# A change to a kernel

A Trainium2 kernel in raw Bass. Each change is traced through the code before it is run; then its result is given, and at the end why.

## The inputs

The reference program's inputs, by name, type and shape:

~~~text
x: float32 [3125, 64]
src: int32 [103125]
dst: int32 [103125]
edge_attr_8: float32 [103125, 8]
edge_type_16: int32 [103125]
L0_gnn_W1l: float32 [64, 64]
L0_gnn_b1l: float32 [64]
L0_gnn_W1r: float32 [64, 64]
L0_gnn_W2l: float32 [64, 64]
L0_gnn_b2l: float32 [64]
L0_gnn_W2r: float32 [64, 64]
L1_gnn_weight: float32 [16, 64, 64]
L2_gnn_W1: float32 [64, 64]
L2_gnn_a1s: float32 [64]
L2_gnn_a1d: float32 [64]
L2_gnn_b1: float32 [64]
L2_gnn_W2: float32 [64, 64]
L2_gnn_a2s: float32 [64]
L2_gnn_a2d: float32 [64]
L2_gnn_b2: float32 [64]
L2_gnn_W3: float32 [64, 64]
L2_gnn_a3s: float32 [64]
L2_gnn_a3d: float32 [64]
L2_gnn_b3: float32 [64]
L3_gnn_W_self1: float32 [64, 64]
L3_gnn_W_neigh1: float32 [64, 64]
L3_gnn_b1: float32 [64]
L3_gnn_gamma1: float32 [64]
L3_gnn_beta1: float32 [64]
L3_gnn_W_self2: float32 [64, 64]
L3_gnn_W_neigh2: float32 [64, 64]
L3_gnn_b2: float32 [64]
L3_gnn_gamma2: float32 [64]
L3_gnn_beta2: float32 [64]
~~~

## The kernel

This version passes the check below. Parts that the changes do not touch are left out, as marked.

~~~python
import concourse.bass as bass
from concourse import mybir
from contextlib import ExitStack
FP32 = mybir.dt.float32
FP16 = mybir.dt.float16
BF16 = mybir.dt.bfloat16
I32 = mybir.dt.int32
U32 = mybir.dt.uint32
ALU = mybir.AluOpType
ACT = mybir.ActivationFunctionType
AX = mybir.AxisListType
N = 3125
# ... lines 13 to 20 left out
GT = 4
# ... lines 22 to 24 left out
SIX = 6
G = -(-GB // SIX) * SIX
TURNS = G // SIX
assert GB % 2 == 0 and TURNS % 2 == 0
# ... lines 29 to 34 left out
FETCHED = {0: 0, 1: 1, 3: 2, 4: 3}
# ... lines 36 to 54 left out
def gnn(nc, x_in, dst_groups, src_groups, src_tiles, dst_tiles, type_tiles, mats_in, vecs_in, rel_in, out):
    ctx = ExitStack()
    with ctx:
        names = set()
        def sem(name, scope=None):
# ... lines 60 to 62 left out
        def sb(name, shape, dt, scope=None):
            return (scope or ctx).enter_context(nc.sbuf_tensor(name, shape, dt))
# ... lines 65 to 89 left out
        src_tab = sb("src_tab", [128, G * GT], mybir.dt.int16, edge_scope)
# ... lines 91 to 123 left out
        with block as block:
# ... lines 125 to 140 left out
            def _(pool):
# ... lines 142 to 151 left out
                pool.partition_all_reduce(gstat[:, 3, 1:2], gstat[:, 3, 0:1], 128,
                                          bass.bass_isa.ReduceOp.max).then_inc(s_spanall, 1)
# ... lines 154 to 163 left out
            def _(dve):
# ... lines 165 to 189 left out
                link(v.tensor_copy(src_tab[:, :], tf[:, 0, :]))
# ... lines 191 to 214 left out
        with nc.Fori(0, passes):
            with nc.Block() as block:
                @block.vector
                def _(dve):
# ... lines 219 to 229 left out
                    def one_hots(g, half):
                        for t in range(GT):
                            last = v.tensor_scalar(col_hot[:, half, t, :], iota_h[:, :], c_tab[:, bass.ds(g * GT + t, 1)],
                                                   None, ALU.is_equal)
                        for t in range(ACT_TILES, GT):
                            last = v.tensor_scalar(src_hot[:, half, t, :], iota_neg[:, :], lo_tab[:, bass.ds(g * GT + t, 1)],
# ... lines 236 to 239 left out
                    with dve.Fori(1, GB // 2) as i:
                        for half in range(2):
                            dve.wait_ge(s_outer, 2 * i + half - 1)
                            one_hots(2 * i + half, half)
# ... lines 244 to 246 left out
                def _(pool):
                    def add_window(g, half):
                        base = pool.value_load(base_row[0:1, bass.ds(g, 1)], min_val=0, max_val=N)
# ... lines 250 to 252 left out
                        win = adj[:, :, bass.ds(base, W)]
                        pool.tensor_tensor(win, win, window[:, half, :].rearrange("p (t w) -> p t w", w=W), ALU.add).then_inc(s_added, 1)
# ... lines 255 to 257 left out
                    with pool.Fori(1, GB // 2) as i:
                        for half in range(2):
                            add_window(2 * i + half, half)
                    pool.wait_ge(s_added, GB)
                @block.scalar
                def _(act):
                    def one_hots(g, half):
                        for t in range(ACT_TILES):
                            last = act.activation(square[:, half, t, :], iota_h[:, 0:128], ACT.Square,
                                                  bias=lo_tab[:, bass.ds(g * GT + t, 1)])
                        last.then_inc(s_sq, 1)
                    def relus(g, half):
                        act.wait_ge(s_sq, g + 1)
                        act.activation(src_hot[:, half, 0:ACT_TILES, :], square[:, half, :, :], ACT.Relu, bias=1.0,
                                       scale=-2.0).then_inc(s_src, 1)
                    def copy_window(g, half, first):
# ... lines 274 to 276 left out
                        act.activation(window[:, half, :], psum[0:P, half, 0:W * NT], ACT.Copy).then_inc(s_window, 1)
# ... lines 278 to 281 left out
                    def groups(i, first):
                        for half in range(2):
                            g = 2 * i + half
                            act.wait_ge(s_src, g - 1)
                            one_hots(g, half)
                            copy_window(g - 2, half, first)
                            relus(g, half)
                    groups(1, True)
                    with act.Fori(2, GB // 2) as i:
# ... lines 291 to 294 left out
                def _(pe):
                    def group(g, half):
                        pe.wait_ge(s_hot, g + 1)
                        pe.wait_ge(s_src, g + 1)
                        for t in range(GT):
                            last = pe.matmul(psum[0:P, half, 0:W * NT], src_hot[:, half, t, 0:P], col_hot[:, half, t, :],
# ... lines 301 to 304 left out
                    with pe.Fori(1, GB // 2) as i:
# ... lines 306 to 315 left out
        def layer_norm_relu(tag, h, tmp, loops=None, dmas=()):
            s_c, s_var, s_std = sem(tag + "_ln_chain"), sem(tag + "_ln_var"), sem(tag + "_ln_std")
            with nc.Block() as block:
# ... lines 319 to 325 left out
                if loops is not None:
                    s_loops = sem(tag + "_self_loops")
                    @block.gpsimd
                    def _(pool):
                        flat = adj[:, :, :].rearrange("p t n -> p (t n)")
                        for lo, hi in ((0, TAIL), (TAIL, NT)):
                            if lo == TAIL:
                                pool.wait_ge(s_reload, 16)
                            with pool.Fori(lo, hi) as t:
                                own = flat[:, bass.ds(t * (AW + P), P)]
# ... lines 336 to 354 left out
        def sage_layer(tag, h, hT, agg, parts, scale, z, bias, w_agg, w_self, mean, after_chunk=None, column_sums=False):
            s_scaled, s_high, s_split, s_t, s_tc, s_agg, s_aggc, s_z, s_zc, s_c = (sem(f"{tag}_{n}") for n in (
                "features_scaled", "high_parts_ready", "parts_ready", "transposed", "transpose_copied", "aggregated", "aggregate_copied", "projected",
                "projection_read", "sage_chain"))
            blocks = lambda half: psum[:, 2 * half:2 * half + 2, :].rearrange("p a b -> p (a b)")\
                .rearrange("p (t q) -> p t q", q=128)
            with nc.Block() as block:
                @block.vector
                def _(dve):
                    v = nc.vector
                    link = Chain(dve, s_c)
                    for c in range(NC):
                        tiles = slice(c * TC, (c + 1) * TC)
# ... lines 368 to 377 left out
                    for c in range(NC):
                        dve.wait_ge(s_z, c + 1)
# ... lines 380 to 388 left out
                        if after_chunk is not None:
                            dve.wait_ge(s_zc, c + 1)
                            after_chunk(link, slice(c * TC, (c + 1) * TC))
                    dve.wait_ge(s_zc, NC)
                @block.scalar
                def _(act):
                    for c in range(NC):
                        tiles = slice(c * TC, (c + 1) * TC)
                        if scale is None:
                            act.activation(parts[:, tiles, 0:D], h[:, tiles, :], ACT.Copy).then_inc(s_high, 1)
                        else:
                            act.wait_ge(s_scaled, c + 1)
                            act.activation(parts[:, tiles, 0:D], z[:, tiles, :], ACT.Copy,
                                           scale=1.0 / LO_SCALE).then_inc(s_high, 1)
                    for c in range(NC):
                        act.wait_ge(s_agg, c + 1)
                        if c >= 2:
                            act.wait_ge(s_z, c - 1)
                        act.activation(agg[:, c % 2, :].rearrange("p (t q) -> p t q", q=P),
                                       blocks(c % 2)[:, 0:TC, 0:P], ACT.Copy).then_inc(s_aggc, 1)
                        act.wait_ge(s_t, c + 1)
                        act.activation(hT[:, c % 2, :].rearrange("p (t q) -> p t q", q=P),
                                       blocks(3)[0:D, 0:TC, 0:P], ACT.Copy).then_inc(s_tc, 1)
                @block.tensor
                def _(pe):
# ... lines 414 to 432 left out
                    def project(c):
# ... lines 434 to 437 left out
                        for t in range(TC):
                            node = slice(t * P, (t + 1) * P)
                            cols = slice(t * D, (t + 1) * D)
                            pe.matmul(psum[0:P, 4, cols], agg[:, c % 2, node], w_agg, start=True, stop=mean)
                            last = pe.matmul(psum[0:P, 5 if mean else 4, cols], hT[:, c % 2, node], w_self,
                                             start=mean, stop=True)
                        last.then_inc(s_z, 1)
# ... lines 445 to 456 left out
                            sums_over_nodes(c - 2)
                        if c >= 1:
                            project(c - 1)
                    if column_sums:
                        sums_over_nodes(NC - 1)
        adj_saved = nc.dram_tensor("adj_saved", [P, (NT - TAIL) * AW], FP16, kind="Internal").ap()
        adj_tail = adj[:, TAIL:NT, :].rearrange("p t n -> p (t n)")
        s_spill, s_reload = sem("adj_tail_saved"), sem("adj_tail_back")
        s_wscale = sem("weights_scaled")
        with nc.Block() as block:
            @block.sync
            def _(sp):
                sp.dma_start(adj_saved, adj_tail).then_inc(s_spill, 16)
            @block.scalar
            def _(act):
                for name in ("L0_W1l", "L0_W2l", "S_neigh1"):
                    w = mats[D:2 * D, MATS.index(name), :]
                    act.activation(w, w, ACT.Copy, scale=1.0 / LO_SCALE).then_inc(s_wscale, 1)
                act.wait_ge(s_wscale, 3)
        with ExitStack() as scope:
            h = sb("l0_h", [P, NT, D], FP32, scope)
            z = sb("l0_z", [P, NT, D], FP32, scope)
            hT = sb("l0_hT", [D, 2, CW], FP32, scope)
            agg = sb("l0_agg", [128, 2, CW], FP32, scope)
            parts = sb("l0_parts", [P, NT, 2 * D], FP16, scope)
            layer_norm_relu("l0", h[:, :, :], z[:, :, :])
            def relu_and_squares(link, tiles):
                v, zc, hc = nc.vector, z[:, tiles, :], h[:, tiles, :]
                link(v.tensor_scalar(zc, zc, 0.0, None, ALU.max))
                link(v.tensor_tensor(hc, zc, zc, ALU.mult))
                link(v.tensor_reduce(stat[:, 0, tiles], hc, AX.X, ALU.add))
            sage_layer("l0a", h[:, :, :], hT, agg, parts, None, z[:, :, :], vec0("L0_b1"), mat("L0_W1l", 128),
                       mat("L0_W1r"), False, after_chunk=relu_and_squares)
            s_c, s_nrm = sem("l0_norm_chain"), sem("l0_norm")
            with nc.Block() as block:
                @block.vector
                def _(dve):
                    v = nc.vector
                    link = Chain(dve, s_c)
                    dve.wait_ge(s_nrm, 1)
                    link(v.tensor_scalar(stat[:, 1, :], stat[:, 1, :], 1e-12, None, ALU.max))
                    link(v.reciprocal(stat[:, 2, :], stat[:, 1, :]))
                    link(v.tensor_tensor(h[:, :, :], z[:, :, :], over_features(stat[:, 2, :]), ALU.mult))
                @block.scalar
                def _(act):
                    act.activation(stat[:, 1, :], stat[:, 0, :], ACT.Sqrt).then_inc(s_nrm, 1)
            sage_layer("l0b", h[:, :, :], hT, agg, parts, None, z[:, :, :], vec0("L0_b2"), mat("L0_W2l", 128),
                       mat("L0_W2r"), False)
            add_residual(nc, sem("l0_residual"), x_sb, z)
        x_saved = nc.dram_tensor("x_saved", [P, NT * D], FP32, kind="Internal").ap()
        x_flat = x_sb[:, :, :].rearrange("p t d -> p (t d)")
        h_parts = x_flat.bitcast(FP16).rearrange("p (t d) -> p t d", d=2 * D)
        table = nc.dram_tensor("h_table", [N, 2 * D], FP16, kind="Internal").ap()
        with ExitStack() as scope:
            h = sb("l1_h", [P, NT, D], FP32, scope)
            tmp = sb("l1_tmp", [P, NT, D], FP32, scope)
            layer_norm_relu("l1", h[:, :, :], tmp[:, :, :], dmas=[(x_saved, x_flat)])
            s_hs, s_table, s_hp, s_lp = (sem("l1_" + n) for n in ("h_scaled", "table_stored", "high_parts", "low_parts"))
            cut = 112
            rows = table.rearrange("(t p) d -> p t d", p=P)
            with nc.Block() as block:
                @block.vector
                def _(dve):
                    nc.vector.tensor_scalar(tmp[:, :, :], h[:, :, :], LO_SCALE, None, ALU.mult).then_inc(s_hs, 1)
                    dve.wait_ge(s_hp, 1)
                    dve.wait_ge(s_hs, 1)
                    nc.vector.scalar_tensor_tensor(h_parts[:, :, D:2 * D], h_parts[:, :, 0:D], -LO_SCALE, tmp[:, :, :],
                                                   ALU.mult, ALU.add).then_inc(s_lp, 1)
                    dve.wait_ge(s_lp, 1)
                @block.scalar
                def _(act):
                    act.activation(h_parts[:, :, 0:D], h[:, :, :], ACT.Copy).then_inc(s_hp, 1)
                @block.sync
                def _(sp):
                    sp.wait_ge(s_lp, 1)
                    sp.dma_start(rows[0:cut], h_parts[0:cut, :, :]).then_inc(s_table, 16)
                    sp.dma_start(rows[cut:P], h_parts[cut:P, :, :]).then_inc(s_table, 16)
                    sp.wait_ge(s_table, 32)
                    sp.wait_ge(s_spill, 16)
        with ExitStack() as scope:
# ... lines 537 to 543 stand in the diff
            ident16 = sb("l1_ident16", [128, 128], FP16, scope)
            zs = sb("l1_z", [2 * D, R, SIX, W], FP32, scope)
            col_tab = sb("l1_col_tab", [128, G * GT], FP32, scope)
            free = adj_all[:, TAIL:NT, :].rearrange("p t n -> p (t n)")
            place = 0
            def carve(count):
                nonlocal place
                place += count
                assert place <= (NT - TAIL) * AW
                return free[:, place - count:place]
            select = carve(SELECTS * 2 * GE).rearrange("p (s e) -> p s e", s=SELECTS)
            key_row = carve(2 * 2 * GE)
            got = carve(4 * GT * 2 * D).rearrange("p (g t d) -> p g t d", g=4, t=GT)
            hot_space = carve(3 * GT * RW)
            hot = hot_space.bitcast(BF16).rearrange("p (s t w) -> p s t w", s=3, t=GT)
            dw_tab = hot_space.bitcast(FP32)[:, 0:G * GT]
            ri = zs[:, 0:4, :, :].rearrange("p r a w -> p (r a w)").bitcast(I32)[:, 0:RW]
            rf = sb("l1_iota", [128, RW], FP16, scope)
            s_iw, s_ic, s_rel, s_relc, s_az, s_pz = (sem("l1_" + n) for n in (
                "iota", "init_chain", "weights_in", "weights_scaled", "zeroed_by_act", "zeroed_by_pool"))
            with nc.Block() as block:
                @block.sync
                def _(sp):
                    sp.dma_start(rel[0:D, :, :], rel_in).then_inc(s_rel, 16)
                    sp.dma_start(rel[D:2 * D, :, :], rel_in).then_inc(s_rel, 16)
                @block.scalar
                def _(act):
                    act.memzero(aggT[:, AW // 3:2 * (AW // 3)]).then_inc(s_az, 1)
                    act.wait_ge(s_az, 1)
                    act.wait_ge(s_rel, 32)
                    act.activation(rel[D:2 * D, :, :], rel[D:2 * D, :, :], ACT.Copy, scale=1.0 / LO_SCALE).then_inc(s_relc, 1)
                    act.wait_ge(s_relc, 1)
                @block.gpsimd
                def _(pool):
                    pool.iota(ri, pattern=[[1, RW]], base=0, channel_multiplier=0).then_inc(s_iw, 1)
                    pool.memset(aggT[:, 2 * (AW // 3):], 0.0).then_inc(s_pz, 1)
                    pool.wait_ge(s_pz, 1)
                @block.vector
                def _(dve):
                    v = nc.vector
                    link = Chain(dve, s_ic)
                    link(v.memset(aggT[:, 0:AW // 3], 0.0))
                    link(v.memset(pass_off[:, :], 0.0))
                    link(v.tensor_copy(ident16[:, :], ident[:, :]))
                    dve.wait_ge(s_iw, 1)
                    link(v.tensor_copy(rf[:, :], ri))
            s_gc, s_ix0, s_ix, s_tick, s_hot, s_asq, s_ahot, s_z, s_zs, s_sum, s_added, s_sel, s_selmm, s_picked, s_pT, s_turned = (
                sem("l1_" + n, scope) for n in (
                    "pass_chain", "first_indices", "indices_ready", "wait_carrier", "hot_ready", "first_squares", "first_hot_ready",
                    "z_in_psum", "z_copied", "summed", "window_added", "select_ready", "select_used", "picked_copied",
                    "picked_T_copied", "picked_turned"))
            s_got = [sem(f"l1_gathered{k}", scope) for k in range(4)]
            s_first = [sem(f"l1_first_rows{k}", scope) for k in range(2)]
# ... lines 597 to 602 stand in the diff
                with nc.Block() as block:
                    @block.sync
                    def _(sp):
                        def keys(j, half):
                            rows = key_table[bass.ds(SIX * j + SIX + 4, 2), :].rearrange("(o g) e -> o (g e)", o=1)
                            sp.dma_start(key_row[0:P, half * 2 * GE:(half + 1) * 2 * GE], rows.to_broadcast([P, 2 * GE]))\
                                .then_inc(s_key, 16)
                        keys(0, 0)
                        sp.wait_ge(s_key, 16)
                        keys(1, 1)
                        with sp.Fori(1, TURNS // 2 - 1) as q:
                            for half in range(2):
                                sp.wait_ge(s_sel, NT * (2 * q - 1 + half) + 1)
                                keys(2 * q + half, half)
                        sp.wait_ge(s_sel, NT * (TURNS - 3) + 1)
                        keys(TURNS - 2, 0)
                    @block.gpsimd
                    def _(pool):
                        def gather(to, index, done):
                            for t in range(GT):
                                pool.indirect_dma_start(
# ... lines 624 to 647 stand in the diff
                            slot = pos % 3
                            act.activation(hot[:, slot, 0, :], rf[:, :], ACT.Square, scale=-1.0,
                                           bias=col_tab[:, bass.ds(j * (SIX * GT) + OFFSETS[pos] * GT, 1)]).then_inc(s_asq, 1)
                        def relu(j, pos):
                            slot = pos % 3
# ... lines 653 to 662 stand in the diff
                                act.activation(picked_T[:, k, :], psum[:, 3 + k, :], ACT.Copy).then_inc(s_pT, 1)
                        def picked_out(j):
                            for k in range(2):
                                act.wait_ge(s_turned, 2 * (j - 1) + k + 1)
                                act.activation(pair_pick[:, k, :, :].rearrange("p t d -> p (t d)"),
                                               psum[:, 5 + k, :], ACT.Copy).then_inc(s_picked, 1)
                        def z_out(j, pos):
                            act.wait_ge(s_z, SIX * j + pos + 1)
                            if pos == 0 and not static(j, 0):
# ... lines 672 to 678 stand in the diff
                                if pos == 1 and not static(j, 0):
                                    picked_out(j)
                                later = (j, pos + 2) if pos + 2 < SIX else (j + 1, pos + 2 - SIX)
# ... lines 682 to 699 stand in the diff
                            n = SIX * j + pos
                            slot, bank = pos % 3, pos % 2
                            pe.wait_ge(s_hot, n + 1)
                            pe.wait_ge(s_ahot, n + 1)
                            if pos in FETCHED:
                                pe.wait_ge(s_got[FETCHED[pos]], 16 * GT * (j + 1))
                                rows = got[:, FETCHED[pos], :, :]
                            else:
                                if static(j, 0):
                                    pe.wait_ge(s_first[PICKED[pos]], 16 * GT)
                                else:
                                    pe.wait_ge(s_picked, 2 * (j - 1) + PICKED[pos] + 1)
                                rows = pair_pick[:, PICKED[pos], :, :]
                            if not (static(j, 0) and pos < 2):
                                pe.wait_ge(s_zs, n - 1)
                            for t in range(GT):
                                last = pe.matmul(psum[:, bank, 0:RW], rows[:, t, :], hot[:, slot, t, :],
                                                 start=(t == 0), stop=(t == GT - 1))
                            last.then_inc(s_z, 1)
                        def outputs(j):
                            pe.wait_ge(s_zs, SIX * j + SIX)
                            if not static(j, 0):
                                pe.wait_ge(s_added, SIX * j)
                            for r in range(R):
                                last = pe.matmul(psum[0:D, 2, 0:SIX * W], rel[:, r, :],
                                                 zs[:, r, :, :].rearrange("p a w -> p (a w)"), start=(r == 0),
                                                 stop=(r == R - 1))
                            last.then_inc(s_sum, 1)
                        def pick(j, lo, hi):
                            for k in range(lo, hi):
                                if k % 2 == 0:
                                    pe.wait_ge(s_sel, NT * j + min(k + 2, NT))
                                for t in range(2):
                                    last = pe.matmul(psum[:, 3 + t, :], h_parts[:, k, :],
                                                     select[0:P, k % SELECTS, t * GE:(t + 1) * GE],
                                                     start=(k == 0), stop=(k == NT - 1), skip_group_check=True)
                                last.then_inc(s_selmm, 1)
                        def turned(j):
                            for k in range(2):
                                pe.wait_ge(s_pT, 2 * (j - 1) + k + 1)
                                for t in range(GT):
                                    edge = slice(t * ET, (t + 1) * ET)
                                    last = pe.matmul(psum[:, 5 + k, edge], picked_T[:, k, edge], ident16[:, :],
                                                     start=True, stop=True)
                                last.then_inc(s_turned, 1)
                        def turn(j):
                            for pos, lo, hi in ((0, 0, 4), (1, 4, 8), (2, 8, 12), (3, 12, 18), (4, 18, 22), (5, 22, NT)):
                                z(j, pos)
                                if pos == 0 and not static(j, 0):
                                    turned(j)
                                if not static(j, LAST):
                                    pick(j, lo, hi)
                            outputs(j)
                        turn(0)
                        with nc.Fori(1, LAST, engines=[ENG.PE], head_slot={ENG.PE: 0}) as j:
                            turn(j)
                        turn(LAST)
                    @block.vector
                    def _(dve):
                        v = nc.vector
                        link = Chain(dve, s_gc)
                        def hots(j, pos):
                            n = SIX * j + pos
                            if not (isinstance(j, int) and n < 3):
                                dve.wait_ge(s_z, n - 2)
                            for t in range(1, GT):
                                last = v.tensor_scalar(hot[:, pos % 3, t, :], rf[:, :],
                                                       col_tab[:, bass.ds(j * (SIX * GT) + OFFSETS[pos] * GT + t, 1)],
                                                       None, ALU.is_equal)
                            last.then_inc(s_hot, 1)
                        def selects(j, lo, hi):
                            if static(j, LAST):
                                return
                            for k in range(lo, hi):
                                if k % 2 == 0 and not (static(j, 0) and k < 4):
                                    dve.wait_ge(s_selmm, NT * j + min(k + 2, NT) - SELECTS)
                                keys = key_row[0:P, bass.ds((j % 2) * (2 * GE), 2 * GE)]
                                v.tensor_scalar(select[0:P, k % SELECTS, :], keys, node_key[:, k:k + 1],
                                                None, ALU.is_equal).then_inc(s_sel, 1)
                        def base_of(j, pos):
                            return dve.value_load(base_row[0:1, bass.ds(SIX * j + OFFSETS[pos], 1)], min_val=0, max_val=N)
                        def add_window(j, pos, base):
                            if pos == 0:
                                dve.wait_ge(s_sum, j + 1)
                            if not static(SIX * j + pos, 0):
                                dve.wait_ge(s_added, SIX * j + pos)
                            win = aggT[:, bass.ds(base, W)]
                            v.tensor_tensor(win, win, psum[0:D, 2, pos * W:(pos + 1) * W], ALU.add).then_inc(s_added, 1)
                        def turn(j):
                            if not static(j, LAST):
                                dve.wait_ge(s_key, 16 * (j + 1))
                            selects(j, 0, 4)
                            hots(j, 1)
                            selects(j, 4, 8)
                            hots(j, 2)
                            for pos in range(SIX):
                                if not static(j, 0):
                                    base = base_of(j - 1, pos)
                                selects(j, 8 + pos, 9 + pos)
                                if not static(j, 0):
                                    add_window(j - 1, pos, base)
                                if pos == 3:
                                    hots(j, 3)
                            selects(j, 14, 18)
                            hots(j, 4)
                            selects(j, 18, 22)
                            hots(j, 5)
                            selects(j, 22, NT)
                            if not static(j, LAST):
                                hots(j + 1, 0)
# ... lines 810 to 817 left out
                        turn(0)
                        with nc.Fori(1, LAST, engines=[ENG.DVE], head_slot={ENG.DVE: 0}) as j:
                            turn(j)
                        turn(LAST)
                        for pos in range(SIX):
                            add_window(LAST, pos, base_of(LAST, pos))
# ... lines 824 to 828 left out
                for s in (s_gc, s_ix0, s_ix, s_tick, s_hot, s_asq, s_ahot, s_z, s_zs, s_sum, s_added, s_sel, s_selmm, s_picked,
                          s_pT, s_turned, *s_got, *s_first, s_key):
# ... lines 831 to 833 left out
            with nc.Block() as block:
# ... lines 835 to 848 left out
                def _(dve):
                    dve.wait_ge(s_xb, 16)
                    for c in range(NC):
                        dve.wait_ge(s_t, c + 1)
                        tiles = slice(c * TC, (c + 1) * TC)
# ... lines 854 to 896 left out
        with ExitStack() as scope:
# ... lines 898 to 905 left out
            def batch_norm_lrelu(tag, gamma, beta, scale_next=False):
# ... lines 907 to 910 left out
                with nc.Block() as block:
# ... lines 912 to 927 left out
                    def _(dve):
# ... lines 929 to 936 left out
                        for c in range(NC):
                            tiles = slice(c * TC, (c + 1) * TC)
# ... lines 939 to 971 left out
def gat_layer(nc, sem, b):
# ... lines 973 to 982 left out
    with nc.Block() as block:
# ... lines 984 to 1003 left out
        def _(act):
            for c in range(NC):
# ... lines 1006 to 1008 left out
                act.activation(tiled(hT[:, c % 2, :]), blocks(2 * (c % 2))[0:D, 0:TC, 0:P], ACT.Copy).then_inc(s_tc, 1)
        @block.gpsimd
        def _(pool):
            pool.wait_ge(s_ext, 1)
            pool.partition_all_reduce(ext[0:P, 2:4], ext[0:P, 0:2], P, bass.bass_isa.ReduceOp.max).then_inc(s_ext2, 1)
        @block.vector
        def _(dve):
# ... lines 1016 to 1018 left out
            for c in range(NC):
                tiles = slice(c * TC, (c + 1) * TC)
# ... lines 1021 to 1041 left out
    def max_step(dve, k, out, dst):
        if isinstance(k, int) and k == 0:
            return nc.vector.tensor_scalar(out, adj[:, 0, dst], a_unit[:, 0:1], None, ALU.min)
        return nc.vector.scalar_tensor_tensor(out, adj[:, bass.ds(k, 1), dst].rearrange("p a q -> p (a q)"),
                                              a_unit[:, bass.ds(k, 1)], out, ALU.min, ALU.max)
    def shifts(link, first, count):
        tiles = slice(first * TC, (first + count) * TC)
# ... lines 1049 to 1057 left out
    with nc.Block() as block:
        @block.vector
        def _(dve):
            v = nc.vector
            both = slice(0, 2 * CW)
            max_step(dve, 0, mx, both).then_inc(s_m, 1)
            with dve.Fori(1, NT) as k:
# ... lines 1065 to 1090 left out
        def _(pe):
# ... lines 1092 to 1094 left out
            def degrees(k):
                for t in range(NT):
                    last = pe.matmul(psum[0:P, 7, t:t + 1], adj[:, bass.ds(k, 1), t * P:(t + 1) * P]
# ... lines 1098 to 1102 left out
            with pe.Fori(first + 1, last_k) as k:
# ... lines 1104 to 1115 left out
        def _(act):
            act.wait_ge(s_rt, 1)
            act.activation(rT, psum[0:4 * TC, 6, 0:P], ACT.Copy).then_inc(s_rtc, 1)
# ... lines 1119 to 1135 left out
    def turn(slots, c, i, s):
        return sum(len(slots(a)) for a in range(c)) * (NT // RING) + i * len(slots(c)) + slots(c).index(s) + 1
    with nc.Block() as block:
# ... lines 1139 to 1149 left out
        def _(dve):
            v = nc.vector
            link = Chain(dve, s_nc)
            def exponent(c, k, s):
# ... lines 1154 to 1156 left out
                v.scalar_tensor_tensor(ring[:, s, :], rrow[:, c % 2, 1, :], k_s[:, bass.ds(k, 1)], rrow[:, c % 2, 0, :],
                                       ALU.add, ALU.max).then_inc(s_pre, 1)
            def weight(c, i, s):
# ... lines 1160 to 1163 left out
                v.scalar_tensor_tensor(ring[:, s, :], ring[:, s, :], 2.0, adj[:, bass.ds(k, 1), c * CW:(c + 1) * CW]
                                       .rearrange("p a q -> p (a q)"), ALU.min, ALU.mult).then_inc(s_w, 1)
            def next_max(c, k):
# ... lines 1167 to 1172 left out
                half = c % 2
                max_step(dve, k, mx[:, half * CW:(half + 1) * CW], slice((c + 2) * CW, (c + 3) * CW)).then_inc(s_next, 1)
            def turns(c, lo, hi):
                with dve.Fori(lo, hi) as i:
# ... lines 1177 to 1203 left out
        def _(pool):
            for c in range(NC):
                def mask(k, s):
                    pool.wait_ge(s_exp, c * NT + k + 1)
                    pool.tensor_tensor(ring[:, s, :], ring[:, s, :], adj[:, bass.ds(k, 1), c * CW:(c + 1) * CW]
                                       .rearrange("p a q -> p (a q)"), ALU.mult).then_inc(s_wp, 1)
                with pool.Fori(0, NT // RING) as i:
# ... lines 1211 to 1213 left out
        def _(act):
            def exp(c, i, s):
                k = i * RING + s
                act.wait_ge(s_pre, c * NT + k + 1)
                if s in pool_slots(c):
                    act.activation(ring[:, s, :], ring[:, s, :], ACT.Relu, scale=-1.0,
                                   bias=neg_a_s[:, bass.ds(k, 1)]).then_inc(s_bound, 1)
                    act.wait_ge(s_bound, turn(pool_slots, c, i, s))
                    act.activation(ring[:, s, :], ring[:, s, :], ACT.Exp, scale=-1.0).then_inc(s_exp, 1)
                else:
                    act.activation(ring[:, s, :], ring[:, s, :], ACT.Exp, bias=a_s[:, bass.ds(k, 1)]).then_inc(s_exp, 1)
            def sums_out(c):
                act.wait_ge(s_mm, (c + 1) * NT)
                act.activation(tiled(oT[:, :]), blocks(2 * (c % 2))[0:D + 1, 0:TC, 0:P], ACT.Copy).then_inc(s_oT, 1)
            def sums_in(c):
                act.wait_ge(s_ot, c + 1)
                act.activation(o_all[:, c * TC:(c + 1) * TC, :],
                               psum[0:P, 6, 0:TC * (D + 1)].rearrange("p (t d) -> p t d", d=D + 1), ACT.Copy).then_inc(s_oc, 1)
            def turns(c, lo, hi):
                with act.Fori(lo, hi) as i:
                    for s in range(RING):
                        exp(c, i, s)
            for c in range(NC):
# ... lines 1237 to 1245 left out
                if 2 <= c + 1 < NC:
# ... lines 1247 to 1249 left out
                    act.activation(rT[0:2 * TC, :], psum[0:2 * TC, 7, 0:P], ACT.Copy).then_inc(s_nrc, 1)
# ... lines 1251 to 1255 left out
        def _(pe):
            def product(c, k):
                i, s = divmod(k, RING)
                if s in pool_slots(c):
                    pe.wait_ge(s_wp, turn(pool_slots, c, i, s))
                else:
                    pe.wait_ge(s_w, turn(dve_slots, c, i, s))
# ... lines 1263 to 1276 left out
            for c in range(NC):
                if c >= 2:
                    pe.wait_ge(s_oT, c - 1)
                for k in range(NT):
                    product(c, k)
                    if 2 <= c + 1 < NC and k == RING - 1:
                        pe.wait_ge(s_next, c * NT)
                        half = (c + 1) % 2
                        for t in range(TC):
                            last = pe.transpose(blocks(4)[0:P, t, 0:P], mx[:, half * CW + t * P:half * CW + (t + 1) * P],
# ... lines 1287 to 1320 left out
def kernel(**inputs):
# ... lines 1322 to 1324 left out
    a = {k: np.asarray(v) for k, v in inputs.items()}
# ... lines 1326 to 1350 left out
    arrays = {"in_" + k: np.ascontiguousarray(v) for k, v in arrays.items()}
    nc = bacc.Bacc("TRN2", target_bir_lowering=False, num_devices=1)
    args = [nc.dram_tensor(k, v.shape, mybir.dt.from_np(v.dtype), kind="ExternalInput").ap() for k, v in arrays.items()]
# ... lines 1354 to 1357 left out
~~~

## The check

Each version is built for the chip and then run in the instruction-level simulator with its race detector on. The run must end, and the outputs must be finite and agree with the reference within bounds. A version can fail by a data race, a semaphore race, a deadlock, NaN or inf, wrong values, a read of memory that it has not written, or a refusal by the build. The simulator fills memory that was never written with NaN and refuses most reads of bytes that still belong to an earlier tile.

## Change 1, to the kernel above

~~~diff
--- before.py
+++ after.py
@@ -537,7 +537,7 @@
             RW = R * W
             aggT = sb("l1_aggT", [D, AW], FP32, scope)
             rel = sb("l1_rel", [2 * D, R, D], FP32, scope)
-            idx = sb("l1_idx", [128, 4 * GT], U32, scope)
+            idx = sb("l1_idx", [128, 2, 4 * GT], U32, scope)
             idx_first = sb("l1_idx_first", [128, 2 * GT], U32, scope)
             pair_pick = sb("l1_picked", [128, 2, GT, 2 * D], FP16, scope)
             picked_T = sb("l1_picked_T", [2 * D, 2, GE], FP16, scope)
@@ -597,6 +597,7 @@
             s_key = sem("l1_keys_in", scope)
             ENG = mybir.EngineType
             LAST = TURNS - 1
+            FREED = {k: pos + 1 for pos, k in FETCHED.items()}
             def static(j, value):
                 return isinstance(j, int) and j == value
             with nc.Fori(0, passes):
@@ -624,24 +625,27 @@
                                     out=to[:, t, :], out_offset=None, in_=table[:, :],
                                     in_offset=bass.IndirectOffsetOnAxis(ap=index[:, t:t + 1], axis=0),
                                 ).then_inc(done, 16)
-                        def fetch(j):
-                            for half in range(2):
-                                pool.wait_ge(s_ix, 2 * j + half - 1)
+                        def fetch(j, half):
+                            pool.wait_ge(s_ix, j)
+                            for k in range(4):
+                                pool.wait_ge(s_z, SIX * (j - 1) + FREED[k])
                                 pool.sem_inc(s_tick, 1)
-                                for k in (2 * half, 2 * half + 1):
-                                    gather(got[:, k, :, :], idx[:, k * GT:(k + 1) * GT], s_got[k])
-                        pool.tensor_copy(idx[:, :], src_tab[:, 0:4 * GT]).then_inc(s_ix0, 1)
+                                gather(got[:, k, :, :], idx[:, half, k * GT:(k + 1) * GT], s_got[k])
+                        pool.tensor_copy(idx[:, 0, :], src_tab[:, 0:4 * GT]).then_inc(s_ix0, 1)
                         pool.tensor_copy(idx_first[:, :], src_tab[:, 4 * GT:6 * GT]).then_inc(s_ix0, 1)
+                        pool.tensor_copy(idx[:, 1, :], src_tab[:, SIX * GT:(SIX + 4) * GT]).then_inc(s_ix, 1)
                         pool.wait_ge(s_ix0, 2)
                         pool.sem_inc(s_tick, 1)
                         for k in range(2):
-                            gather(got[:, k, :, :], idx[:, k * GT:(k + 1) * GT], s_got[k])
+                            gather(got[:, k, :, :], idx[:, 0, k * GT:(k + 1) * GT], s_got[k])
                         gather(pair_pick[:, 0, :, :], idx_first[:, 0:GT], s_first[0])
                         for k in range(2, 4):
-                            gather(got[:, k, :, :], idx[:, k * GT:(k + 1) * GT], s_got[k])
+                            gather(got[:, k, :, :], idx[:, 0, k * GT:(k + 1) * GT], s_got[k])
                         gather(pair_pick[:, 1, :, :], idx_first[:, GT:2 * GT], s_first[1])
-                        with nc.Fori(1, TURNS, engines=[ENG.Pool], head_slot={ENG.Pool: 0}) as j:
-                            fetch(j)
+                        with nc.Fori(0, TURNS // 2 - 1, engines=[ENG.Pool], head_slot={ENG.Pool: 0}) as q:
+                            fetch(2 * q + 1, 1)
+                            fetch(2 * q + 2, 0)
+                        fetch(LAST, 1)
                     @block.scalar
                     def _(act):
                         def square(j, pos):
@@ -653,10 +657,10 @@
                             act.wait_ge(s_asq, SIX * j + pos + 1)
                             act.activation(hot[:, slot, 0, :], hot[:, slot, 0, :], ACT.Relu, scale=-2.0, bias=1.0)\
                                .then_inc(s_ahot, 1)
-                        def indices(j, half):
-                            cols = slice(half * 2 * GT, (half + 1) * 2 * GT)
-                            act.activation(idx[:, cols], src_tab[:, bass.ds((j + 1) * (SIX * GT) + half * 2 * GT, 2 * GT)],
-                                           ACT.Copy).then_inc(s_ix, 1)
+                        idx_flat = idx[:, :, :].rearrange("p h c -> p (h c)")
+                        def indices(j):
+                            act.activation(idx_flat[:, bass.ds((j % 2) * (4 * GT), 4 * GT)],
+                                           src_tab[:, bass.ds((j + 2) * (SIX * GT), 4 * GT)], ACT.Copy).then_inc(s_ix, 1)
                         def picked_T_out(j):
                             act.wait_ge(s_selmm, NT * j)
                             for k in range(2):
@@ -672,7 +676,7 @@
                                 act.wait_ge(s_sum, j)
                             act.activation(zs[:, :, pos, :], psum[:, pos % 2, 0:RW].rearrange("p (r w) -> p r w", w=W),
                                            ACT.Copy).then_inc(s_zs, 1)
-                        def turn(j):
+                        def turn(j, indexed):
                             for pos in range(SIX):
                                 if pos == 0 and not static(j, 0):
                                     picked_T_out(j)
@@ -682,18 +686,19 @@
                                 if not (static(j, LAST) and pos + 2 >= SIX):
                                     square(*later)
                                 z_out(j, pos)
-                                if pos in (1, 4) and not static(j, LAST):
-                                    indices(j, 0 if pos == 1 else 1)
+                                if pos == 4 and indexed:
+                                    indices(j)
                                 if not (static(j, LAST) and pos + 2 >= SIX):
                                     relu(*later)
                         act.wait_ge(s_gc, 7)
                         for pos in range(2):
                             square(0, pos)
                             relu(0, pos)
-                        turn(0)
-                        with nc.Fori(1, LAST, engines=[ENG.Activation], head_slot={ENG.Activation: 0}) as j:
-                            turn(j)
-                        turn(LAST)
+                        turn(0, True)
+                        with nc.Fori(1, LAST - 1, engines=[ENG.Activation], head_slot={ENG.Activation: 0}) as j:
+                            turn(j, True)
+                        turn(LAST - 1, False)
+                        turn(LAST, False)
                     @block.tensor
                     def _(pe):
                         def z(j, pos):
~~~

### Trace

1. Hunks in order.
 - `idx` becomes `[128, 2, 4 * GT]` U32.
 - `FREED = {k: pos + 1 ...}` is new: {0: 1, 1: 2, 2: 4, 3: 5}.
 - Pool: `fetch(j, half)` waits on `s_ix` once and on `s_z` per k, increments `s_tick`, and gathers into `got[:, k]` from `idx[:, half]`. A third `pool.tensor_copy` fills `idx[:, 1, :]` and increments `s_ix`. The prologue gathers use half 0. The loop is unrolled by two, with `fetch(LAST, 1)` after it.
 - ACT: `indices(j)` writes half `j % 2` for turn j + 2 and increments `s_ix`.
 - ACT: `turn(j, indexed)` calls `indices` at pos 4 only. `turn(LAST - 1, False)` is peeled off.

2. Space and shapes. With GT = 4, `idx` goes from 64 to 128 bytes per partition. The growth is small and the total cannot be formed. `idx[:, half, k * GT:(k + 1) * GT]` drops the integer dimension, as `to[:, t, :]` relies on for `got[:, k, :, :]`, so `index[:, t:t + 1]` is `[128, 1]`. `idx_flat` merges two adjacent dimensions, and its highest element is 4·GT + 4·GT = 32, the row length.

3. Operand legality. The third Pool copy reads int16 `src_tab` in SBUF and writes U32 SBUF, with no PSUM operand. ACT reads int16 and writes U32 at an offset of 0 or 16 elements, a multiple of four bytes. The expression `(j % 2) * ...` inside `bass.ds` has the form that the DVE's `key_row` line uses with its own loop variable.

4. Do the columns of `src_tab` stay in range? `indices(j)` reads (j + 2)·24 to (j + 2)·24 + 16. It is called for j = 0 and for j = 1 to LAST − 2, so the last target turn is LAST. That ends at LAST·24 + 16, below G·GT = TURNS·24. Turn 1 has its columns 24 to 40 copied by Pool. Turn 0 has columns 0 to 16 and `idx_first` has 16 to 24. Every turn has one writer.

5. Parity in the Pool loop. q = 0 gives fetch(1, 1) and fetch(2, 0). The last q is TURNS/2 − 2, giving fetch(TURNS − 3, 1) and fetch(TURNS − 2, 0). Then comes fetch(LAST, 1). TURNS is even by the assert, so LAST is odd and half 1 agrees. `indices(j)` puts turn j + 2 in half j % 2, the same parity.

6. Is `got[k]` overwritten while PE still reads it? `z(j, pos)` ends with `last.then_inc(s_z, 1)`, bringing `s_z` to 6j + pos + 1. Fetch(1) waits for 1, 2, 4 and 5, which are groups 0, 1, 3 and 4 of turn 0, exactly those that read `got[0]` to `got[3]` by `FETCHED`. A middle trip, fetch(8), waits for 43, 44, 46 and 47, which are turn 7's. The Trainium skill's page on TensorE says that matmuls complete in program order, so the increment on the last matmul covers the group.

7. Do two batches share `s_got[k]` in flight? PE waits `16 * GT * (j + 1)` before the group whose `s_z` releases the next batch. The earlier four gathers are therefore complete, and the count cannot be filled by a later batch.

8. Is an index half overwritten while a gather still reads it? `indices(j)` follows `z_out(j, 4)`, which waits `s_z` >= 6j + 5. That needs groups 0, 1, 3 and 4 of turn j, hence all four `s_got` counts. All gathers that read half j % 2 have landed. ACT's write of half 0 at turn 0 is safe, and so is its write of half 1 at turn 1 against the gathers of fetch(1).

9. Cycles. Fetch(1) needs `s_z` >= 5, and turn 0's gathers precede it on Pool. PE at (1, 0) needs `s_got[0]` >= 128, released at `s_z` >= 1. Fetch(2) needs `s_ix` >= 2, from `indices(0)` after turn 0's group 4, plus `s_z` >= 7 from turn 1, which fetch(1) feeds. At the end, fetch(LAST) needs `s_ix` >= LAST: one from Pool, and LAST − 1 from ACT at j = 0 to LAST − 2. The total equals LAST. No cycle appears.

10. The peeled ACT turn. `turn(LAST - 1, False)` still does `square`, `z_out` and `relu` with `later` reaching (LAST, 0) and (LAST, 1). `turn(LAST, False)` skips its last two. The counts of `s_asq`, `s_ahot` and `s_zs` do not change.

11. Which increment meets `pool.wait_ge(s_ix, j)`? Before, every increment of `s_ix` came from ACT. Now the first is `pool.tensor_copy(idx[:, 1, :], ...).then_inc(s_ix, 1)` and the rest come from ACT. For j = 1 the wait is for 1, meant for the Pool copy. `indices(0)` raises the same semaphore by 1 as well. Is it ordered after the Pool copy has completed?

12. Following the chain back from `indices(0)`: it waits for `s_z` >= 5, PE's group (0, 4) waits for `s_got[3]` >= 64, and those gathers are issued by Pool after the third copy was issued. Pool's only completion wait in between is `pool.wait_ge(s_ix0, 2)`, which counts the first two copies alone. The third copy increments only `s_ix`, and its first waiter is fetch(1) itself. What the chain holds is issue order on Pool, with no completion wait.

13. Does Pool's queue order supply the completion? The Trainium skill's page on GPSIMD calls consecutive Pool instructions no barrier between Q7 cores: a core starts the next instruction once its own share is done, and completion gates only what waits on the semaphore. Its page on DMA has two Q7 cores generate the descriptors. So the gathers can go out, land and release PE and ACT while no wait of Pool's shows the third copy complete. ACT's increment can then stand as the 1 that fetch(1) takes, and fetch(1) would read `idx[:, 1]` without a wait that shows the copy complete.

14. Step 13 is remote in time, since five groups of gathers and matmuls lie between, but no wait closes it. From fetch(2) on, the wait for 2 needs both the Pool increment and `indices(0)`, so later trips are sound. On the likely timing the values are right.

15. Clears. `s_ix` and `s_tick` stand in the list at the end of the pass. The lines that clear them are left out, so nothing is concluded from them.

16. Weighing. Buffers, parity, counts and the new `s_z` gates hold. The one open place is `s_ix` raised from Pool and from ACT, with fetch(1) waiting for 1 and only Pool issue order between the two increments. Numerically the run should come out right. A race detector that counts completion only through semaphores should report two increments able to meet one wait. One that takes Pool's order as completion would let it pass. The forecast is a semaphore race on `s_ix`, with a pass close behind; in that case the riskiest access is the gather from `idx[:, 1]`, closed by `s_ix` >= 1.

Verdict before the run: it fails with a semaphore race (chance of passing: 42 in 100).

### Result

The version failed with a semaphore race.

~~~text
SemaphoreRace: Activation (I-2089) increments semaphore 172:l1_indices_ready from 1 to 2 and is not ordered after Pool (I-14968)'s wait for it >= 1, which can be met by Pool (I-1777) (incremented it to 1) and also by this update: on hardware the wait may pass after either.
~~~

## Trying a fix

Steps 11 to 13 found it: Pool I-1777 is the third copy, I-14968 is fetch(1)'s wait for 1, and Activation I-2089 is `indices(0)`, going from 1 to 2. A repair must complete that copy before the prologue gathers, from which the ACT increment descends.

~~~diff
--- before.py
+++ after.py
@@ -636,4 +636,5 @@
                         pool.tensor_copy(idx[:, 1, :], src_tab[:, SIX * GT:(SIX + 4) * GT]).then_inc(s_ix, 1)
                         pool.wait_ge(s_ix0, 2)
+                        pool.wait_ge(s_ix, 1)
                         pool.sem_inc(s_tick, 1)
                         for k in range(2):
~~~

The added wait precedes every gather, and `indices(0)` needs `s_z` >= 5, which needs those gathers. Its increment therefore follows both the new wait and the Pool increment that fetch(1) counts. Later ACT increments follow one another in ACT's queue. All counts and buffers stay unchanged, and the copy depends on nothing later, so no cycle arises. The remaining risk is a second fault hidden by the first, such as one in the new `s_z` gates or the index halves. Chance of passing: 86 in 100.

The patched version passed the check.

The run confirms that the wait for the third copy before the prologue gathers cures the race; the patched version was not run on a chip. "A repair must complete that copy before the prologue gathers" is too strong: the wait could stand just before the loop `for k in range(2, 4):`, since `indices(0)` needs `s_got[3]`.

## Why change 1 failed

An increment that a wait for at least a count did not count is safe when it is ordered after the wait, or after the increments that the wait counted. The message shows the case with neither order.

Before the change only ACT raised `s_ix`, in its own order; the Pool start copies used `s_ix0`.

On a chip the GPSIMD page gives no barrier between Q7 cores; with five groups of work between, whether a stale index read would occur is not settled, and no run shows it.

The trace in hindsight. The forecast was right: steps 11 to 13 decided it.

Step 14 is false where it says "the wait for 2 needs both the Pool increment and `indices(0)`". `indices(1)` needs only `s_z` >= 11, which `fetch(1)` feeds, so with the Pool copy still open `indices(0)` and `indices(1)` also make 2. `indices(0)` is in either sum, so half 0 is still written. Its "later trips are sound" does not follow either: `indices(1)` writes half 1 for turn 3, and in the failing version no wait puts that write after the completion of the third Pool copy, which writes the same half. The wait added in the patched version orders both. For the same reasons step 16 is false where it says that the buffers hold and that the one open place is the wait of `fetch(1)`.

Step 2 is off by one where it calls 32 the highest element of `idx_flat`: 32 is the end of the slice, and the last element is 31. Its conclusion that the slice fits holds.

The doubt left in step 16, whether a checker takes Pool's issue order as completion, is settled: it does not. The failing run ended in the race report, so it does not test step 16's "Numerically the run should come out right". The patched version passed the check, its outputs included. Step 15 rested on left-out lines and concluded nothing.

To carry over. When a change gives a semaphore a second incrementing engine, check for each wait for at least a count that every increment it does not count is ordered after the wait or after the increments that it counts; a Pool instruction's issue order does not supply its completion.
